# A change to a kernel

A Trainium2 kernel in raw Bass. Each change is traced through the code before it is run; then its result is given, and at the end why.

## The inputs

From the reference program:

~~~python
kernel_name = 'mk_gnn_resnorm_d4_gnn_r16_7f1e6d'
~~~

The reference program's inputs, by name, type and shape:

~~~text
x: float32 [3125, 256]
src: int32 [103125]
dst: int32 [103125]
edge_type_32: int32 [103125]
edge_weight: float32 [103125]
edge_weight1: float32 [103125, 1]
node_vec: float32 [3125]
L0_gnn_Wq: float32 [256, 256]
L0_gnn_bq: float32 [256]
L0_gnn_Wk: float32 [256, 256]
L0_gnn_bk: float32 [256]
L0_gnn_Wv: float32 [256, 256]
L0_gnn_bv: float32 [256]
L0_gnn_Wskip: float32 [256, 256]
L0_gnn_bskip: float32 [256]
L0_gnn_gamma: float32 [256]
L0_gnn_beta: float32 [256]
L1_gnn_bases: float32 [8, 256, 256]
L1_gnn_w_comp: float32 [32, 8]
L2_gnn_fc1_w: float32 [256, 256]
L2_gnn_attn_l1: float32 [8, 32]
L2_gnn_attn_r1: float32 [8, 32]
L2_gnn_bias1: float32 [256]
L2_gnn_fc2_w: float32 [256, 256]
L2_gnn_attn_l2: float32 [1, 256]
L2_gnn_attn_r2: float32 [1, 256]
L2_gnn_bias2: float32 [256]
L2_gnn_wb0: float32 [256, 256]
L2_gnn_bb0: float32 [256]
L2_gnn_wb1: float32 [256, 512]
L2_gnn_bb1: float32 [256]
L3_gnn_gat_w: float32 [256, 256]
L3_gnn_gat_a_src: float32 [4, 64]
L3_gnn_gat_a_tgt: float32 [4, 64]
L3_gnn_gat_b: float32 [256]
L3_gnn_ln_local_g: float32 [256]
L3_gnn_ln_local_b: float32 [256]
L3_gnn_ln_global_g: float32 [256]
L3_gnn_ln_global_b: float32 [256]
L3_gnn_ln2_g: float32 [256]
L3_gnn_ln2_b: float32 [256]
L3_gnn_in_proj_w: float32 [512, 256]
L3_gnn_conv_w: float32 [256, 4]
L3_gnn_conv_b: float32 [256]
L3_gnn_x_proj_w: float32 [48, 256]
L3_gnn_dt_proj_w: float32 [256, 16]
L3_gnn_dt_proj_b: float32 [256]
L3_gnn_A_log: float32 [256, 16]
L3_gnn_D_param: float32 [256]
L3_gnn_out_proj_w: float32 [256, 256]
L3_gnn_wl: float32 [256, 256]
L3_gnn_wg: float32 [256, 256]
L3_gnn_ff1_w: float32 [512, 256]
L3_gnn_ff1_b: float32 [512]
L3_gnn_ff2_w: float32 [256, 512]
L3_gnn_ff2_b: float32 [256]
~~~

## The kernel

This version passes the check below. Parts that the changes do not touch are left out, as marked.

~~~python
from contextlib import ExitStack
import concourse.bass as bass
from concourse import mybir
F32 = mybir.dt.float32
I32 = mybir.dt.int32
BF16 = mybir.dt.bfloat16
ALU = mybir.AluOpType
ACT = mybir.ActivationFunctionType
X = mybir.AxisListType.X
P = 128
N = 3125
E = 103125
F = 256
T = (N + P - 1) // P
NP = T * P
RELS = 32
BASES = 8
EP = 125
EC = E // EP
HIST_HI, HIST_LO = 50, 64
HB = 32
EC_PAD = 832
S = 8
# ... lines 24 to 27 left out
WORDS = 5
META = WORDS * S
# ... lines 30 to 35 stand in the diff
    def __init__(self, eng, sem, base=0):
        self.eng, self.sem, self.base, self.n = eng, sem, base, 0
    def add(self, ins):
        ins.then_inc(self.sem, 1)
        self.n += 1
    def wait(self):
        self.eng.wait_ge(self.sem, self.base + self.n)
    def do(self, ins):
        self.add(ins)
        self.wait()
def new_steps(eng, sem):
    eng.sem_clear(sem)
    return Steps(eng, sem)
# ... lines 49 to 54 left out
def on_all(vec, n=P):
    return rows_of(vec).to_broadcast([n, vec.shape[0]])
def prime(pool, dr, spare, sem):
    pool.dma_start(spare[:], dr["info"][0:1, :]).then_inc(sem, 16)
def tile_loop(nc, eng, first, end):
    return nc.Fori(first, end, engines=(eng.engine,), head_slot={eng.engine: 0})
# ... lines 61 to 63 left out
def count_edges(nc, io, dr, runs, runs_stored):
    with ExitStack() as ctx:
        def sb(name, shape, dt=F32):
            return ctx.enter_context(nc.sbuf_tensor(name, shape, dt))
        names = ["e_pads", "e_loaded", "e_iota", "e_steps", "e_casts", "e_hot0", "e_hot1", "e_summed0", "e_summed1",
                 "e_zeroed", "e_hist", "e_counts", "e_packed", "e_runs", "e_stored"]
        sems = {n[2:]: nc.alloc_semaphore(n) for n in names}
# ... lines 71 to 81 left out
        iota = sb("e_io", [EP, HIST_LO], BF16)
# ... lines 83 to 95 left out
                sp.dma_start(tile[:, 0:EC], rows).then_inc(sems["loaded"], 16)
                sp.dma_start(tile[0:EP - 1, EC:W], rows[1:EP, 0:RUN]).then_inc(sems["loaded"], 16)
# ... lines 98 to 109 left out
            nc.gpsimd.iota(iota_i[:], [[1, HIST_LO]], base=0, channel_multiplier=0).then_inc(sems["iota"], 1)
        @block.vector
        def _(v):
            st = Steps(v, sems["steps"])
# ... lines 114 to 116 left out
            v.wait_ge(sems["iota"], 1)
            st.do(nc.vector.tensor_copy(iota[:], iota_i[:]))
            v.wait_ge(sems["loaded"], 16 * 7)
# ... lines 120 to 142 left out
            act.wait_ge(sems["loaded"], 16 * 7)
# ... lines 144 to 160 left out
            pe.wait_ge(sems["steps"], 1)
# ... lines 162 to 175 left out
def order_nodes(nc, io, dr, runs_stored):
    with ExitStack() as ctx:
        def sb(name, shape, dt=F32):
            return ctx.enter_context(nc.sbuf_tensor(name, shape, dt))
        names = ["n_pad", "n_degrees", "n_loaded", "n_iota", "n_steps", "n_starts", "n_stored", "n_reloaded", "n_keys",
                 "n_keys_stored", "n_info", "n_scattered", "n_limits", "n_signs", "n_placed"]
        sems = {n[2:]: nc.alloc_semaphore(n) for n in names}
        deg_all = sb("n_degall", [P, NP])
        junk = sb("n_junk", [P, NP], BF16)
# ... lines 185 to 187 left out
        deg, start, key, nv = (sb("n_" + k, [P, T]) for k in ("deg", "start", "key", "nv"))
# ... lines 189 to 192 left out
        info = sb("n_infosb", [P, T, 4], I32)
        cnt = sb("n_cnt", [P, 4])
        lane_i, col_i = sb("n_lanei", [P, 1], I32), sb("n_coli", [P, P], I32)
        lane, col, tri = sb("n_lane", [P, 1]), sb("n_col", [P, P]), sb("n_tri", [P, P])
# ... lines 197 to 216 left out
                sp.wait_ge(sems["keys"], 1)
                sp.dma_start(dr["keys"].rearrange(by_col, p=P), key[:]).then_inc(sems["keys_stored"], 16)
# ... lines 219 to 223 left out
        def _(pool):
            nc.gpsimd.memset(nv[:], 1.0e30).then_inc(sems["pad"], 1)
            nc.gpsimd.iota(lane_i[:], [[0, 1]], base=0, channel_multiplier=1).then_inc(sems["iota"], 1)
            nc.gpsimd.iota(col_i[:], [[1, P]], base=0, channel_multiplier=0).then_inc(sems["iota"], 1)
            nc.gpsimd.iota(node_i[:], [[P, T]], base=0, channel_multiplier=1).then_inc(sems["iota"], 1)
            pool.wait_ge(sems["info"], 4)
            for t in range(T):
                pool.wait_ge(sems["placed"], t + 1)
                pool.indirect_dma_start(out=dr["info"], in_=info[:, t, :], in_offset=None,
                                        out_offset=bass.IndirectOffsetOnAxis(ap=place[:, t:t + 1], axis=0)
# ... lines 234 to 236 left out
        def _(v):
            st = Steps(v, sems["steps"])
            v.wait_ge(sems["iota"], 3)
# ... lines 240 to 247 left out
            v.wait_ge(sems["loaded"], 16 * 4)
            st.do(v.tensor_tensor_scan(cum[:], row[:], zero[:], 0.0, ALU.add, ALU.add))
            v.tensor_tensor(cum[:], cum[:], row[:], ALU.subtract).then_inc(sems["starts"], 1)
            v.tensor_tensor(key[:], key[:], nv[:], ALU.add).then_inc(sems["keys"], 1)
            def others(t):
                own = deg[:, t:t + 1]
                lo, hi = t * P, (t + 1) * P
                if t:
                    st.add(v.tensor_scalar(junk[:, 0:lo], deg_all[:, 0:lo], own, 0.0, ALU.is_ge, ALU.add,
                                           accum_out=cnt[:, 0:1]))
                else:
                    st.add(v.memset(cnt[:, 0:1], 0.0))
                if t < T - 1:
                    st.add(v.tensor_scalar(junk[:, hi:NP], deg_all[:, hi:NP], own, 0.0, ALU.is_gt, ALU.add,
                                           accum_out=cnt[:, 1:2]))
                else:
                    st.add(v.memset(cnt[:, 1:2], 0.0))
            def own_tile(t):
                own = deg[:, t:t + 1]
                block_of = deg_all[:, t * P:(t + 1) * P]
                st.do(v.tensor_scalar(junk[:, 0:P], block_of, own, 0.0, ALU.is_gt, ALU.add, accum_out=cnt[:, 2:3]))
                st.do(v.scalar_tensor_tensor(junk[:, 0:P], block_of, own, tri[:], ALU.is_equal, ALU.mult,
                                             accum_out=cnt[:, 3:4]))
            def rank(t):
                own_tile(t)
                if by_act(t):
                    v.wait_ge(sems["signs"], acts(t + 1))
                    st.do(v.scalar_tensor_tensor(cnt[:, 0:1], signs[:, t, 0:1], float(NP - P), signs[:, t, 1:2],
# ... lines 276 to 278 left out
                else:
                    others(t)
                    st.wait()
                    st.do(v.tensor_reduce(total[:], cnt[:, 0:4], X, ALU.add))
# ... lines 283 to 286 left out
            v.tensor_copy(info[:, :, 0], node_i[:]).then_inc(sems["info"], 1)
# ... lines 288 to 295 stand in the diff
        def _(act):
            act.wait_ge(sems["degrees"], 32)
            act.wait_ge(sems["limits"], 2)
            for t in range(T):
                if by_act(t):
# ... lines 301 to 303 left out
                    for k, (lo, hi, limit) in enumerate(((0, t * P, at_least), ((t + 1) * P, NP, above))):
                        if lo < hi:
                            act.activation(sign[turn % 2][:, lo:hi], deg_all[:, lo:hi], ACT.Sign, bias=limit[:, t:t + 1],
                                           accum_out=signs[:, t, k:k + 1]).then_inc(sems["signs"], 1)
    finish(nc, list(sems.values()))
def fetch_nodes(nc, io, dr, kp, pr):
    with ExitStack() as ctx:
        def sb(name, shape, dt=F32):
            return ctx.enter_context(nc.sbuf_tensor(name, shape, dt))
        names = ["f_loaded", "f_steps", "f_zero", "f_pad", "f_iota"]
        sems = {n[2:]: nc.alloc_semaphore(n) for n in names}
        first = sb("f_first", [1, T], I32)
        tile_i, tile_no = sb("f_tilei", [1, T], I32), sb("f_tileno", [1, T])
        per_i = sb("f_per", [1, 3, T], I32)
        per = sb("f_perf", [1, 3, T])
# ... lines 319 to 326 left out
        def _(sp):
            with nc.allow_non_contiguous_dma(reason="records of four words"):
                sp.dma_start(kp["info"][:], dr["info"].rearrange("(t p) w -> p t w", p=P)).then_inc(sems["loaded"], 16)
                sp.dma_start(first[:], dr["info"].rearrange("(t p) w -> p w t", p=P)[0:1, 2, :]
                             ).then_inc(sems["loaded"], 16)
            sp.wait_ge(sems["loaded"], 32)
        @block.gpsimd
        def _(pool):
            nc.gpsimd.iota(i1[:], [[1, P]], base=0, channel_multiplier=0).then_inc(sems["iota"], 1)
            nc.gpsimd.iota(i2[:], [[0, 1]], base=0, channel_multiplier=1).then_inc(sems["iota"], 1)
            nc.gpsimd.iota(i3[:], [[1, S]], base=0, channel_multiplier=0).then_inc(sems["iota"], 1)
            nc.gpsimd.iota(tile_i[:], [[1, T]], base=1, channel_multiplier=0).then_inc(sems["iota"], 1)
# ... lines 339 to 352 left out
            st = Steps(v, sems["steps"])
# ... lines 354 to 357 left out
            v.wait_ge(sems["iota"], 4)
# ... lines 359 to 364 left out
            v.wait_ge(sems["loaded"], 32)
# ... lines 366 to 406 left out
def build_slots(nc, io, dr, kp, pr):
    with ExitStack() as ctx:
        def sb(name, shape, dt=F32):
            return ctx.enter_context(nc.sbuf_tensor(name, shape, dt))
# ... lines 411 to 413 left out
        sems = {n[2:]: nc.alloc_semaphore(n) for n in names}
        x_in = [nc.alloc_semaphore(f"b_x{t}") for t in range(T)]
# ... lines 416 to 426 left out
        xt = [[sb(f"p_xt{k}{j}", [P, 2, P]) for j in range(2)] for k in range(2)]
# ... lines 428 to 432 left out
        PER = 11
# ... lines 434 to 443 left out
            st = Steps(v, sems["steps"])
# ... lines 445 to 448 left out
                v.tensor_scalar(starts[k][:], kp["info"][:, :, 1], float(k * RUN), None, ALU.add
                                ).then_inc(sems["tables"], 1)
            st.add(v.tensor_scalar(edge[:], kp["info"][:, :, 1], float(W), None, ALU.add))
# ... lines 452 to 481 left out
                v.wait_ge(sems["made"], 2 * t + 1)
# ... lines 483 to 485 left out
                v.wait_ge(sems["made"], 2 * t + 2)
# ... lines 487 to 584 left out
                        pe.wait_ge(sems["xt"], 2 * (t - 2) + k + 1)
# ... lines 586 to 591 left out
                    pe.wait_ge(sems["xt"], 2 * t + k + 1)
# ... lines 593 to 609 left out
                        act.wait_ge(sems["made"], 2 * (t - 2) + k + 1)
                    act.wait_ge(sems["turned"], 2 * t + k + 1)
                    act.activation(xt[k][j][:], ps_t[k][j], ACT.Copy).then_inc(sems["xt"], 1)
# ... lines 613 to 620 left out
    finish(nc, [*sems.values(), *x_in, pr["loaded"]])
# ... lines 622 to 639 left out
    v.tensor_scalar(small[:, 8:9], small[:, 7:8], EPS, None, ALU.add).then_inc(sems["variance"], 1)
def normal_apply(v, st, sems, small, out, src, n, gain=None, offset=None):
    v.wait_ge(sems["root"], n)
# ... lines 643 to 650 left out
    act.wait_ge(sems["variance"], n)
    act.activation(small[:, 9:10], small[:, 8:9], ACT.Sqrt).then_inc(sems["root"], 1)
# ... lines 653 to 685 left out
        self.before, self.pairs = code >> TAIL_BITS, count >> 1
# ... lines 687 to 703 left out
        self.pairs, self.tail = later >> 1, later & 1
# ... lines 705 to 727 left out
def visit(eng, kp, t, chunk, in_first=None):
# ... lines 729 to 749 left out
        def sb(name, shape, dt=F32):
            return ctx.enter_context(nc.sbuf_tensor(f"{layer}_{name}", shape, dt))
        def sem(name):
            s = nc.alloc_semaphore(f"{layer}_{name}")
            all_sems.append(s)
            return s
# ... lines 756 to 758 left out
        begun, folded = sem("begun"), sem("folded")
        pace, steps, logits_ready, probs_ready = sem("pace"), sem("steps"), sem("logits_ready"), sem("probs_ready")
        loaded, rows_ready, written, xt_ready = sem("loaded"), sem("rows_ready"), sem("written"), sem("xt_ready")
        turned, made, pre_gelu, gelu_done = sem("turned"), sem("made"), sem("pre_gelu"), sem("gelu_done")
        new_x, ended, summed, added = sem("new_x"), sem("ended"), sem("summed"), sem("added")
        probs_in = sem("probs_in")
        sems = {"stats": sem("stats"), "variance": sem("variance"), "root": sem("root")}
# ... lines 766 to 779 left out
            own = sb("own", [P, 8])
        logit, logit2 = sb("logit", [P, S + 1, h]), sb("logit2", [P, S, h])
        prob = ps_prob[:, 0:(S + 1) * h].rearrange("p (s h) -> p s h", h=h)
        top, new_top, den, part = (sb(n, [P, h]) for n in ("top", "newtop", "den", "part"))
# ... lines 784 to 791 left out
        xt, ht = sb("xt", [P, 2, P]), sb("ht", [P, 2, P])
        stage = sb("stage", [P, F + HN])
        node = sb("node", [P, 2], I32)
# ... lines 795 to 956 left out
                st.add(v.tensor_copy(node[:, 0:1], kp["info"][:, bass.ds(t, 1), 0]))
# ... lines 958 to 978 left out
            def tile(t, first):
                w = Visit(v, kp, t)
                st = new_steps(v, steps)
                st.add(v.memset(top[:], LOW))
                st.add(v.tensor_copy(own[:] if layer == "conv" else own[:, 0:H],
                                     tile_of(kp["a"], t) if layer == "conv" else
                                     kp["er"][:, bass.ds(t, 1), 0:H].rearrange("p a h -> p (a h)")))
                st.wait()
                v.sem_inc(begun, 1)
                logits(st, w, 0, 0)
                if not first:
                    n = st.n
                    end_tile(st, t - 1, w.chunks)
                    v.sem_inc(ended, 1)
                    assert st.n - n == END, (layer, 2, st.n - n)
                if not pe_sums:
                    st.do(v.memset(den[:], 0.0))
                weigh(st, w, 0, 0)
                if not first:
                    finish_tile(st, t - 1, 0)
                logits(st, w, 0, 1)
                if not first:
                    finish_tile(st, t - 1, 1)
                weigh(st, w, 0, 1)
                if not first:
                    finish_tile(st, t - 1, 2)
                done = PRO if first else TILE
                assert st.n == done + 2 * PER, (layer, 3, st.n, done, PER)
                def chunk(w, a, b):
                    st = new_steps(v, steps)
                    logits(st, w, a, b)
                    weigh(st, w, a, b)
                    assert st.n == PER, (layer, 0, st.n)
                    v.sem_inc(ended, 1)
                v.sem_inc(ended, 1)
                with v.If(w.pairs > 1):
                    with v.Fori(1, w.pairs) as a:
                        chunk(w, a, 0)
                        chunk(w, a, 1)
                with v.If(w.tail > 0):
                    chunk(w, w.pairs, TAIL_BUF)
# ... lines 1020 to 1133 left out
def count_pairs(nc, dr, kp):
    G, HALF = P // D8, P // D8 // 2
    with ExitStack() as ctx:
        def sb(name, shape, dt=F32):
            return ctx.enter_context(nc.sbuf_tensor("c_" + name, shape, dt))
        names = ["iota", "made_iota", "record_in", "turned", "taken", "steps", "hot0", "hot1", "summed0", "summed1",
                 "counted", "freed", "stored0", "stored1", "pace"]
        sems = {n: nc.alloc_semaphore("c_" + n) for n in names}
# ... lines 1142 to 1145 left out
        number, base = sb("number", [P, STRETCH], BF16), sb("base", [P, 1])
        part_i = sb("parti", [P, G], I32)
        rest, key = sb("rest", [P, G, 2], BF16), sb("key", [P, G, 2], BF16)
# ... lines 1149 to 1170 left out
                sp.wait_ge(sems["turned"], r)
# ... lines 1172 to 1174 left out
            nc.gpsimd.iota(number_i[:], [[1, STRETCH]], base=0, channel_multiplier=0).then_inc(sems["iota"], 1)
            nc.gpsimd.iota(lane_i[:], [[0, 1]], base=0, channel_multiplier=1).then_inc(sems["iota"], 1)
        @block.vector
        def _(v):
            st = Steps(v, sems["steps"])
            st.add(v.memset(zero[:], 0.0))
            st.add(v.memset(tiny[:], TINY))
            v.wait_ge(sems["iota"], 2)
# ... lines 1183 to 1187 left out
                st = new_steps(v, sems["steps"])
                v.wait_ge(sems["turned"], r + 1)
# ... lines 1190 to 1219 left out
                             ).then_inc(sems["turned"], 1)
# ... lines 1221 to 1251 left out
        def _(act):
            act.sem_inc(sems["freed"], COUNT_BANKS)
            act.wait_ge(sems["made_iota"], 1)
            def store(t):
                act.wait_ge(sems["freed"], COUNT_BANKS * (t + 2))
                act.dma_start(dr["pairs"][t].rearrange("(g d) (m r) -> (d m) g r", d=D8, r=STRETCH),
# ... lines 1258 to 1271 left out
def dense_layer(nc, io, dr, kp):
# ... lines 1273 to 1280 left out
    with ExitStack() as ctx:
        def sb(name, shape, dt=F32):
# ... lines 1283 to 1289 stand in the diff
        vec = {n: sb("v_" + n, [P, w]) for n, w in (("L2_gnn_bias2", F), ("L3_gnn_gat_a_src", F),
# ... lines 1291 to 1294 left out
        el_row, el_low = sb("elrow", [P, NP]), sb("ellow", [P, NP])
        er_part = sb("erpart", [P, T])
        diag = [sb(f"diag{k}", [P, P]) for k in range(2)]
        pairs = [sb(f"pairs{k}", [P, NP]) for k in range(2)]
        logit = [sb(f"logit{k}", [P, NP]) for k in range(2)]
        room = kp["b"][:].rearrange("p t f -> p (t f)")
        weight = [room[:, k * NP:(k + 1) * NP] for k in range(2)]
        flipped = sb("flipped", [P, NP])
        top, lift = ([sb(f"{n}{k}", [P, 1]) for k in range(2)] for n in ("top", "lift"))
        minus_half = sb("minushalf", [P, 1])
        part, tmp = sb("part", [P, 1]), sb("tmp", [P, F])
# ... lines 1306 to 1309 left out
        xt = sb("xt", [P, 2, P])
# ... lines 1311 to 1318 left out
        def _(sp):
            sp.dma_start(table[:], dr["gat2"].rearrange("(h p) w -> p h w", p=P)).then_inc(sems["table_in"], 16)
            for n in vec:
                flat = io[n] if len(io[n].shape) == 1 else io[n].rearrange("a b -> (a b)")
                sp.dma_start(vec[n][:, 0:F], on_all(flat)).then_inc(sems["loaded"], 16)
            sp.dma_start(w_gat[:, :, 0:F], halves(io["gat"])).then_inc(sems["loaded"], 16)
            for t in range(T):
                if t > 1:
                    sp.wait_ge(sems["masked"], t - 1)
                sp.dma_start(pairs[t % 2][:], dr["pairs"][t]).then_inc(pairs_in[t % 2], 16)
        @block.gpsimd
        def _(pool):
            def scatter(t):
                k = t % 3
                pool.wait_ge(sems["rows_ready"], t + 1)
                pool.indirect_dma_start(out=dr["gat3"], in_=stage[k][:], in_offset=None,
                                        out_offset=bass.IndirectOffsetOnAxis(ap=kp["info"][:, t, 0:1], axis=0)
                                        ).then_inc(written[k], 16)
# ... lines 1337 to 1342 stand in the diff
            def base(t):
# ... lines 1344 to 1346 left out
                nc.gpsimd.tensor_tensor(a, a, vec["L2_gnn_bias2"][:], ALU.add).then_inc(sems["based"], 1)
            def root(t):
                pool.wait_ge(sems["variance"], t + 1)
                st.do(nc.gpsimd.tensor_scalar(small[t % 2][:, 9:10], small[t % 2][:, 7:8], EPS, None, ALU.add))
                nc.gpsimd.tensor_tensor(small[t % 2][:, 8:9], small[t % 2][:, 9:10], minus_half[:], ALU.pow
                                        ).then_inc(sems["root"], 1)
# ... lines 1353 to 1358 stand in the diff
                if t + 2 < T:
                    base(t + 2)
# ... lines 1361 to 1364 left out
        def _(v):
            st = Steps(v, sems["steps"])
# ... lines 1367 to 1376 left out
            v.wait_ge(sems["loaded"], 16 * LOADS)
            for k in range(2):
                for i, name in enumerate(("L3_gnn_gat_a_src", "L3_gnn_gat_a_tgt")):
                    st.do(v.tensor_tensor(tmp[:], w_gat[:, k, 0:F], vec[name][:, 0:F], ALU.mult))
                    st.do(v.tensor_reduce(w_gat[:, k, F + i * HN:F + (i + 1) * HN],
                                          tmp[:].rearrange("p (h d) -> p h d", h=HN), X, ALU.add))
            v.sem_inc(sems["folded"], 1)
            v.wait_ge(sems["el_kept"], 2 * GROUPS)
            def mask(t):
                z, x = logit[t % 2], pairs[t % 2]
# ... lines 1387 to 1401 left out
                v.wait_ge(sems["based"], t + 1)
# ... lines 1403 to 1406 left out
                v.sem_inc(sems["variance"], 1)
            def new_rows(t):
                k = t % 2
                if t > 2:
                    v.wait_ge(sems["rows_ready"], t - 2)
                    v.wait_ge(written[t % 3], 32 * (t // 3))
                v.wait_ge(sems["root"], t + 1)
                st.do(v.tensor_scalar(cur[t % 3][:], out[k][:], small[k][:, 6:7], small[k][:, 8:9], ALU.subtract, ALU.mult))
                v.sem_inc(sems["new_x"], 1)
# ... lines 1416 to 1425 left out
        def _(act):
            def keep_el(g):
                first, end = part_of(g)
# ... lines 1429 to 1441 left out
            def keep_group(t, g):
                first, end = part_of(g)
# ... lines 1444 to 1450 left out
                act.wait_ge(sems["turned"], t + 1)
                act.activation(xt[:], ps_t, ACT.Copy).then_inc(sems["xt"], 1)
# ... lines 1453 to 1476 left out
        def _(pe):
# ... lines 1478 to 1486 left out
            def flip(n):
                t, g = n // GROUPS, n % GROUPS
                first, end = part_of(g)
# ... lines 1490 to 1497 left out
            def sum_group(n):
                t, g = n // GROUPS, n % GROUPS
                first, end = part_of(g)
# ... lines 1501 to 1503 left out
                for h in range(first, end):
# ... lines 1505 to 1507 left out
            def turn_rows(t):
                pe.wait_ge(sems["new_x"], t + 1)
                transposed(pe, ps_t, cur[t % 3], ident).then_inc(sems["turned"], 1)
            def project(t):
                pe.wait_ge(sems["xt"], t + 1)
                if t:
                    pe.wait_ge(sems["rows_ready"], t)
                product(pe, ps_row, xt, w_gat).then_inc(sems["made"], 1)
# ... lines 1516 to 1531 left out
    return normal_apply(v, st, sems, small, out, src, sems["roots_before"] + sems["roots_asked"], gain, offset)
# ... lines 1533 to 1538 stand in the diff
        def sem(name):
            s = nc.alloc_semaphore("rel_" + name)
            all_sems.append(s)
            return s
        all_sems = []
        indexed, gathered, spread, released = (
            [sem(f"{n}{b}") for b in range(3)] for n in ("indexed", "gathered", "spread", "released"))
        loaded, iota_made, zeroed, cleared = sem("loaded"), sem("iota"), sem("zeroed"), sem("cleared")
        record_in, record_taken = sem("record_in"), sem("record_taken")
        record_turned, decoded = sem("record_turned"), sem("decoded")
        hot_turned, hot_in, weights_made, weighed = sem("hot_turned"), sem("hot_in"), sem("weights_made"), sem("weighed")
# ... lines 1550 to 1555 stand in the diff
        record, words = sb("record", [C, J, 3 * S]), sb("words", [C, 3, P])
        coming, norm = sb("coming", [P, C], I32), sb("norm", [P, C])
# ... lines 1558 to 1564 left out
        spares = [sb(f"spare{b}", [1, 4], I32) for b in range(4)]
        small, out, cur, tmp = sb("small", [P, 12]), sb("out", [P, F]), sb("cur", [P, F]), sb("tmp", [P, F])
# ... lines 1567 to 1575 stand in the diff
        ps_hot = bank[5][:].rearrange("p (i c) -> p i c", i=4)
        ps_made, weight = bank[6][:, 0:C * BASES], bank[6][:, C * BASES:2 * C * BASES]
        ps_end = bank[7]
# ... lines 1579 to 1592 stand in the diff
                             io["L1_gnn_w_comp"]).then_inc(loaded, 16)
            def load_record(r):
                sp.dma_start(record[:], dr["slots"][bass.ds(r * 2, 2) if not isinstance(r, int) else slice(0, 2)
                                                    ].rearrange("k (g d) w -> (k g) d w", d=J)[:, :, 2 * S:5 * S]
                             ).then_inc(record_in, 16)
# ... lines 1598 to 1613 stand in the diff
            limit = pool.to_reg(NP - 1)
            def gather(w, a, b):
# ... lines 1616 to 1619 left out
                for g in range(S):
                    pool.indirect_dma_start(
                        out=rows[b][:, g, :], out_offset=None, in_=dr["x1"],
                        in_offset=bass.IndirectOffsetOnAxis(ap=index[b][:, g:g + 1], axis=0),
                        bounds_check=limit, oob_is_err=False).then_inc(gathered[b], 16)
            def scatter(t):
                pool.wait_ge(rows_ready, t + 2)
                pool.sem_inc(pace, 1)
                pool.indirect_dma_start(out=dr["gat1"], in_=stage[:], in_offset=None,
                                        out_offset=bass.IndirectOffsetOnAxis(ap=node[:, 0:1], axis=0)
# ... lines 1630 to 1644 left out
        def _(v):
            st = Steps(v, steps)
# ... lines 1647 to 1657 stand in the diff
                v.wait_ge(record_turned, r + 2)
                v.wait_ge(hot_turned, r + 1)
# ... lines 1660 to 1665 left out
                v.tensor_tensor(hot[:], over_dims(ps_record[:, 2, :], RELS), over_slots(kind_no[:], C), ALU.is_equal
# ... lines 1667 to 1683 left out
            def node_sums(st, t):
                v.wait_ge(summed, t + 1)
# ... lines 1686 to 1728 stand in the diff
                decode(w.records + a + 1)
                hand_index(0, 0, w.uses(a, 0))
# ... lines 1731 to 1739 stand in the diff
                with v.If(w.tail > 0):
                    tail(w)
# ... lines 1742 to 1746 left out
            for k in range(2):
                for i, name in enumerate((left, right)):
                    st.do(v.tensor_tensor(tmp[:], fc1[:, k, 0:F], name[:], ALU.mult))
# ... lines 1750 to 1767 stand in the diff
            def take_record(r):
# ... lines 1769 to 1785 left out
            def finish_tile(t):
                root_of(act, sems, small, t + 1)
                act.wait_ge(turned, t + 1)
                act.activation(xt[:], ps_t, ACT.Copy).then_inc(xt_ready, 1)
                act.activation(tile_of(kp["x"], t), cur[:], ACT.Copy)
                act.wait_ge(made, t + 1)
                act.wait_ge(written, 16 + 16 * t)
                act.activation(stage[:], ps_end[:, 0:F + HN], ACT.Copy)
                act.activation(kp["er"][:, bass.ds(t, 1), 0:HN].rearrange("p a h -> p (a h)"),
                               ps_end[:, F + HN:wide], ACT.Copy).then_inc(rows_ready, 1)
            def tile(t, before):
                w = Visit(act, kp, t)
                take_record(w.records + 1)
                if before is not None:
                    take_sums(before, w.before, w.tails)
                take_hot(w.records + 1)
                if before is not None:
                    finish_tile(before)
                with act.If(w.pairs > 1):
                    with act.Fori(1, w.pairs) as a:
                        take_record(w.records + a + 1)
                        take_hot(w.records + a + 1)
                with act.If(w.tail > 0):
                    take_record(w.records + w.pairs + 1)
                    take_hot(w.records + w.pairs + 1)
# ... lines 1811 to 1819 left out
        def _(pe):
# ... lines 1821 to 1872 left out
            def pair(w, a, t=None, before=None):
                r = w.records + a
                turn_record(r + 1)
                if before is not None:
                    apply_bases(before, 0)
                add_chunk(w, a, 0, t)
                if before is not None:
                    apply_bases(before, 1)
                turn_hot(r + 1)
                pe.wait_ge(spread[1], w.uses(a, 1) + 1)
                make_weights(r + 1)
                add_chunk(w, a, 1)
                if before is not None:
                    finish_tile(before)
# ... lines 1887 to 1892 left out
            def tile(t, before):
                w = Visit(pe, kp, t)
                pair(w, 0, t, before)
                with pe.If(w.pairs > 1):
                    with pe.Fori(1, w.pairs) as a:
                        pair(w, a)
                with pe.If(w.tail > 0):
                    tail(w)
# ... lines 1901 to 1912 left out
def attend_and_scan(nc, io, dr, kp):
    H, D, NS, R = 4, F // 4, 16, 16
    width = F + H
    with ExitStack() as ctx:
        def sb(name, shape, dt=F32):
            return ctx.enter_context(nc.sbuf_tensor("m_" + name, shape, dt))
        def sem(name):
            s = nc.alloc_semaphore("m_" + name)
            all_sems.append(s)
            return s
# ... lines 1923 to 1939 left out
        acc, own = sb("acc", [P, F]), sb("own", [P, 8])
        logit, logit2 = sb("logit", [P, S + 1, H]), sb("logit2", [P, S, H])
        top, new_top, den, part = (sb(n, [P, H]) for n in ("top", "newtop", "den", "part"))
# ... lines 1943 to 1948 left out
        cv, one = sb("cv", [P, 2, P]), sb("one", [P, 1])
# ... lines 1950 to 2075 left out
            def tile(t, has_front, ahead):
                w = Stay(pe, kp, t)
                if has_front:
                    front(t + 1)
                sum_slots(w, 0, FIRST_BUF)
                sum_states(t, has_front)
                if ahead:
                    project(t + 2)
                sum_slots(w, 0, SECOND)
                flow_out(t)
                stay(pe, w, sum_slots)
# ... lines 2087 to 2158 left out
            def tile(t, has_front, ahead):
                w = Stay(act, kp, t)
                if ahead:
                    load_rows(t + 2)
                exp(w, 0, FIRST_BUF)
                if has_front:
                    keep_dbc(t + 1)
                    write_bc(t + 1)
                decay(t)
                if has_front:
                    soft(t + 1)
                exp(w, 0, SECOND)
                if has_front:
                    spread_bc(t + 1)
                if ahead:
                    turn(t + 2)
                    gates(t + 2)
                store(t)
                stay(act, w, exp)
# ... lines 2178 to 2293 left out
            def tile(t, front, ahead, before):
                w = Stay(v, kp, t)
                g = new_steps(v, g_steps)
                g.add(v.memset(den[:], 0.0))
                g.add(v.memset(top[:], LOW))
                g.add(v.tensor_copy(own[:, 0:H], kp["er"][:, bass.ds(t, 1), 0:H].rearrange("p a h -> p (a h)")))
                g.wait()
                v.sem_inc(begun, 1)
                assert g.n == G_PRO
                logits(g, w, 0, FIRST_BUF)
                weigh(g, w, 0, FIRST_BUF, before)
                st = new_steps(v, sems["steps"])
                scan(st, t, 0)
                outflow(st, t, 0)
                scan(st, t, 1)
                outflow(st, t, 1)
                logits(g, w, 0, SECOND)
                weigh(g, w, 0, SECOND)
                assert g.n == G_PRO + 2 * G_PER - 1, g.n
                if front:
                    front_soft_out(st, t + 1)
                if ahead:
                    front_conv(st, t + 2)
                finish_y(st, t)
                assert not front or st.n == PER - (0 if ahead else CONV), ("scan", "PER", st.n)
                def chunk(w, j, b):
                    g = new_steps(v, g_steps)
                    logits(g, w, j, b)
                    weigh(g, w, j, b)
                    assert g.n == G_PER, g.n
                    v.sem_inc(begun, 1)
                stay(v, w, chunk)
                g = new_steps(v, g_steps)
                g.add(v.tensor_copy(tile_of(kp["den"], t), den[:]))
                g.add(v.tensor_copy(tile_of(kp["top"], t), top[:]))
                g.wait()
                v.sem_inc(begun, 1)
# ... lines 2331 to 2345 left out
def join(nc, io, dr, kp, result):
# ... lines 2347 to 2349 left out
    with ExitStack() as ctx:
        def sb(name, shape, dt=F32):
            return ctx.enter_context(nc.sbuf_tensor("j_" + name, shape, dt))
# ... lines 2353 to 2500 left out
        def _(v):
# ... lines 2502 to 2557 left out
            def out_rows(st, i, n):
                tiles = bass.ds(i * B, B)
# ... lines 2560 to 2565 left out
                st.add(v.tensor_copy(node[:], kp["info"][:, tiles, 0]))
                normalise(st, n + 2, o, h, done="out_ready")
            both_sides(st, 0, 0)
            with tile_loop(nc, v, 0, T // B - 1) as i:
                st = new_steps(v, sems["steps"])
# ... lines 2571 to 2573 left out
            st = new_steps(v, sems["steps"])
# ... lines 2575 to 2577 left out
def network(nc, io, result):
    def scratch(name, shape, dt=F32):
        return nc.dram_tensor("scratch_" + name, shape, dt).ap()
    dr = {
        "indeg": scratch("indeg", (NP,)), "outdeg": scratch("outdeg", (NP,)), "starts": scratch("starts", (NP,)),
        "keys": scratch("keys", (NP,)), "info": scratch("info", (NP, 4), I32),
        "runs": scratch("runs", (E, 2 * RUN), I32), "slots": scratch("slots", (CHUNKS_MAX + 6, P, META)),
        "kv": scratch("kv", (NP, 2 * F)), "x1": scratch("x1", (NP, F)),
# ... lines 2586 to 2592 stand in the diff
        runs_stored = nc.alloc_semaphore("runs_stored")
# ... lines 2594 to 2596 left out
    with ExitStack() as ctx:
        def sb(name, shape, dt=F32):
            return ctx.enter_context(nc.sbuf_tensor("k_" + name, shape, dt))
        kp = {
            "info": sb("info", [P, T, 4], I32), "x": sb("x", [P, T, F]), "a": sb("a", [P, T, F]),
# ... lines 2602 to 2607 left out
        with ExitStack() as projections:
            def held(name, shape):
                return projections.enter_context(nc.sbuf_tensor("p_" + name, shape, F32))
            pr = {"x": held("xall", [P, T, F]), "w": held("w", [P, 2, 4 * F]), "bias": held("bias", [P, 4 * F]),
                  "loaded": nc.alloc_semaphore("p_loaded")}
# ... lines 2613 to 2653 left out
~~~

## The check

Each version is built for the chip and then run in the instruction-level simulator with its race detector on. The run must end, and the outputs must be finite and agree with the reference within bounds. A version can fail by a data race, a semaphore race, a deadlock, NaN or inf, wrong values, a read of memory that it has not written, or a refusal by the build. The simulator fills memory that was never written with NaN and refuses most reads of bytes that still belong to an earlier tile.

## Change 1, to the kernel above

~~~diff
--- before.py
+++ after.py
@@ -30,6 +30,7 @@
 CHUNKS_MAX = 2 * ((E + E // P + (RUN - 1) * T) // RUN + T + 1)
 FAR = 1.0e6
 LOW = -1.0e30
+PAST = 3.0e38
 EPS = 1e-5
 assert E == EP * EC and HIST_HI * HIST_LO == NP and EC_PAD % (2 * HB) == 0
 class Steps:
@@ -288,8 +289,7 @@
             v.wait_ge(sems["reloaded"], 16)
             v.tensor_copy(info[:, :, 1], start[:]).then_inc(sems["info"], 1)
             v.tensor_copy(info[:, :, 2], deg[:]).then_inc(sems["info"], 1)
-            v.wait_ge(sems["keys"], 1)
-            v.tensor_copy(info[:, :, 3].bitcast(F32), key[:]).then_inc(sems["info"], 1)
+            v.memset(info[:, :, 3], 0).then_inc(sems["info"], 1)
             for t in range(4, T):
                 rank(t)
         @block.scalar
@@ -1283,7 +1283,7 @@
             return ctx.enter_context(nc.sbuf_tensor("d_" + name, shape, dt))
         names = ["loaded", "table_in", "steps", "diag", "spread", "el_kept", "pairs_in0", "pairs_in1", "base_steps",
                  "masked", "topped", "weights0", "weights1", "flipped", "kept", "group_sum", "sum_taken",
-                 "new_x", "turned", "xt", "made", "rows_ready", "written0", "written1", "written2", "folded", "based", "variance", "root"]
+                 "new_x", "turned", "xt", "made", "rows_ready", "written0", "written1", "written2", "ranked", "folded", "based", "variance", "root"]
         sems = {n: nc.alloc_semaphore("d_" + n) for n in names}
         pairs_in, weights = ([sems[f"{n}{k}"] for k in range(2)] for n in ("pairs_in", "weights"))
         written = [sems[f"written{k}"] for k in range(3)]
@@ -1337,6 +1337,10 @@
                 pool.indirect_dma_start(out=dr["scan_x"], in_=cur[k][:], in_offset=None,
                                         out_offset=bass.IndirectOffsetOnAxis(ap=kp["info"][:, t, 3:4], axis=0)
                                         ).then_inc(written[k], 16)
+            for t in range(T):
+                pool.indirect_dma_start(out=kp["info"][:, t, 3:4], out_offset=None, in_=dr["ranks"],
+                                        in_offset=bass.IndirectOffsetOnAxis(ap=kp["info"][:, t, 0:1], axis=0),
+                                        bounds_check=NP - 1, oob_is_err=False).then_inc(sems["ranked"], 16)
             st = Steps(pool, sems["base_steps"])
             st.do(nc.gpsimd.memset(minus_half[:], -0.5))
             pool.wait_ge(sems["loaded"], 16 * LOADS)
@@ -1353,6 +1357,7 @@
             base(0)
             base(1)
             root(0)
+            pool.wait_ge(sems["ranked"], 16 * T)
             for t in range(T):
                 if t + 1 < T:
                     root(t + 1)
@@ -1533,6 +1538,7 @@
 def relation_layer(nc, io, dr, kp):
     J, C = P // S, 2 * S
     HN, wide = 8, F + 16
+    OTHERS = NP - P
     with ExitStack() as ctx:
         def sb(name, shape, dt=F32):
             return ctx.enter_context(nc.sbuf_tensor("rel_" + name, shape, dt))
@@ -1550,6 +1556,7 @@
         taken, summed, steps, folded = sem("taken"), sem("summed"), sem("steps"), sem("folded")
         new_x, turned, xt_ready, made = sem("new_x"), sem("turned"), sem("xt_ready"), sem("made")
         rows_ready, written, pace, pace_pe = sem("rows_ready"), sem("written"), sem("pace"), sem("pace_pe")
+        ends_set, ranked, ranks_stored = sem("ends_set"), sem("ranked"), sem("ranks_stored")
         sems = {"stats": sem("stats"), "variance": sem("variance"), "root": sem("root")}
         bases = sb("bases", [P, BASES, 2, F])
         comp = sb("comp", [P, 4 * BASES])
@@ -1567,9 +1574,11 @@
         left, right = sb("left", [P, F]), sb("right", [P, F])
         fc1 = sb("fc1", [P, 2, wide])
         xt, stage, node = sb("xt", [P, 2, P]), sb("stage", [P, F + HN]), sb("node", [P, 2], I32)
-        key_all, node_all = sb("keyall", [P, NP]), sb("nodeall", [P, NP], I32)
-        behind, junk = sb("behind", [P, NP], BF16), sb("junk", [P, NP], BF16)
-        mine, tally = sb("mine", [P, 2]), sb("tally", [P, 2])
+        keys = sb("keys", [P, OTHERS + NP + OTHERS])
+        key_own, ranks = sb("keyown", [P, T]), sb("ranks", [P, T], I32)
+        junk = sb("junk", [P, OTHERS], BF16)
+        no_i, no, tri = sb("noi", [P, P + 1], I32), sb("no", [P, P + 1]), sb("tri", [P, P])
+        mine, tally = sb("mine", [P, 1]), sb("tally", [P, 4])
         bank = [ctx.enter_context(nc.psum_tensor(f"rel_ps{k}", [P, 512], F32)) for k in range(8)]
         ps_sums = bank[0:4]
         ps_record = bank[4][:, 0:3 * C].rearrange("p (w c) -> p w c", w=3)
@@ -1579,14 +1588,14 @@
         ps_t = ps_end[:, 0:F].rearrange("p (k c) -> p k c", k=2)
         as_heads = "p (h d) -> p h d"
         LOADS = 4 + BASES + 4
-        START, END = 13, 12
+        START, END = 15, 12
         block = ctx.enter_context(nc.Block())
         @block.sync
         def _(sp):
             for tile, name in ((left, "L2_gnn_attn_l1"), (right, "L2_gnn_attn_r1")):
                 sp.dma_start(tile[:], on_all(io[name].rearrange("a b -> (a b)"))).then_inc(loaded, 16)
             sp.dma_start(fc1[:, :, 0:F], halves(io["fc1"])).then_inc(loaded, 16)
-            sp.dma_start(key_all[:], on_all(dr["keys"])).then_inc(loaded, 16)
+            sp.dma_start(keys[:, OTHERS:OTHERS + NP], on_all(dr["keys"])).then_inc(loaded, 16)
             sp.wait_ge(cleared, 1)
             for i in range(4):
                 sp.dma_start(comp[i * RELS:(i + 1) * RELS, i * BASES:(i + 1) * BASES],
@@ -1598,16 +1607,23 @@
             load_record(0)
             for b in range(BASES):
                 sp.dma_start(bases[:, b, :, :], halves(io["L1_gnn_bases"][b])).then_inc(loaded, 16)
+            with nc.allow_non_contiguous_dma(reason="one word per node"):
+                sp.dma_start(key_own[:], dr["keys"].rearrange("(t p) -> p t", p=P)).then_inc(ranks_stored, 16)
             last = sp.value_load(kp["sched"][0:1, RECORDS, T:T + 1], min_val=1, max_val=CHUNKS_MAX // 2)
             with tile_loop(nc, sp, 1, last + 1) as r:
                 sp.wait_ge(record_taken, r)
                 load_record(r)
+            sp.wait_ge(ranked, T)
+            with nc.allow_non_contiguous_dma(reason="one word per node"):
+                sp.dma_start(dr["ranks"].rearrange("(t p) a -> p (t a)", p=P), ranks[:]).then_inc(ranks_stored, 16)
+            sp.wait_ge(ranks_stored, 32)
         @block.gpsimd
         def _(pool):
             nc.gpsimd.iota(lane_i[:], [[0, 1]], base=0, channel_multiplier=1).then_inc(iota_made, 1)
             nc.gpsimd.iota(kind_i[:], [[1, RELS]], base=0, channel_multiplier=0).then_inc(iota_made, 1)
             nc.gpsimd.iota(node_i[:], [[1, J]], base=0, channel_multiplier=0).then_inc(iota_made, 1)
-            nc.gpsimd.iota(node_all[:], [[1, NP]], base=0, channel_multiplier=0).then_inc(iota_made, 1)
+            nc.gpsimd.iota(no_i[:, 0:P], [[1, P]], base=0, channel_multiplier=0).then_inc(iota_made, 1)
+            nc.gpsimd.iota(no_i[:, P:P + 1], [[0, 1]], base=0, channel_multiplier=1).then_inc(iota_made, 1)
             prime(pool, dr, spares[3], written)
             for b in range(3):
                 prime(pool, dr, spares[b], gathered[b])
@@ -1647,11 +1663,13 @@
             v.memset(comp[:], 0.0).then_inc(cleared, 1)
             for b in range(3):
                 v.memset(rows[b][:], 0.0).then_inc(zeroed, 1)
-            v.wait_ge(iota_made, 4)
+            v.wait_ge(iota_made, 5)
             st.add(v.tensor_scalar(lane_i[:], lane_i[:], 3, None, ALU.logical_shift_right))
             st.add(v.tensor_copy(kind_no[:], kind_i[:]))
             st.add(v.tensor_copy(node_no[:], node_i[:]))
+            st.add(v.tensor_copy(no[:], no_i[:]))
             st.wait()
+            st.add(v.tensor_scalar(tri[:], no[:, 0:P], no[:, P:P + 1], None, ALU.is_lt))
             st.do(v.tensor_copy(lane[:], lane_i[:]))
             st.do(v.tensor_scalar(mask[:], node_no[:], lane[:], None, ALU.is_equal))
             def decode(r):
@@ -1686,43 +1704,49 @@
                 st.do(v.scalar_tensor_tensor(out[:], ps_end[:, 0:F], 0.0, tile_of(kp["x"], t), ALU.max, ALU.add))
                 normal_stats(v, st, sems, small, out[:])
             def rank_key(st, t, place):
+                first = OTHERS + t * P
+                own = keys[:, bass.ds(first, P)]
                 if place == 0:
-                    st.add(v.tensor_copy(mine[:, 0:1], kp["info"][:, bass.ds(t, 1), 3].bitcast(F32)))
-                    st.do(v.tensor_copy(mine[:, 1:2], kp["info"][:, bass.ds(t, 1), 0]))
-                    st.add(v.tensor_scalar(behind[:], node_all[:], mine[:, 1:2], None, ALU.is_gt))
+                    st.do(v.tensor_copy(mine[:], key_own[:, bass.ds(t, 1)]))
+                    st.add(v.tensor_scalar(junk[:], keys[:, bass.ds(first - OTHERS, OTHERS)], mine[:], 0.0, ALU.is_le,
+                                           ALU.add, accum_out=tally[:, 0:1]))
                 elif place == 1:
-                    st.add(v.tensor_scalar(junk[:], key_all[:], mine[:, 0:1], -1.0, ALU.is_le, ALU.add,
-                                           accum_out=tally[:, 0:1]))
+                    st.add(v.tensor_scalar(junk[:], keys[:, bass.ds(first + P, OTHERS)], mine[:], 0.0, ALU.is_lt,
+                                           ALU.add, accum_out=tally[:, 1:2]))
                 else:
-                    st.do(v.scalar_tensor_tensor(junk[:], key_all[:], mine[:, 0:1], behind[:], ALU.is_equal, ALU.mult,
-                                                 accum_out=tally[:, 1:2]))
-                    st.do(v.tensor_tensor(kp["info"][:, bass.ds(t, 1), 3], tally[:, 0:1], tally[:, 1:2], ALU.subtract))
+                    st.do(v.tensor_scalar(junk[:, 0:P], own, mine[:], 0.0, ALU.is_lt, ALU.add,
+                                          accum_out=tally[:, 2:3]))
+                    st.do(v.scalar_tensor_tensor(junk[:, 0:P], own, mine[:], tri[:], ALU.is_equal, ALU.mult,
+                                                 accum_out=tally[:, 3:4]))
+                    st.do(v.tensor_reduce(mine[:], tally[:], X, ALU.add))
+                    v.tensor_copy(ranks[:, bass.ds(t, 1)], mine[:]).then_inc(ranked, 1)
+                    v.wait_ge(ranked, t + 1)
             def new_rows(st, t):
                 v.wait_ge(written, 16 + 16 * t)
-                st.add(v.tensor_copy(node[:, 0:1], mine[:, 1:2]))
+                st.add(v.tensor_copy(node[:, 0:1], kp["info"][:, bass.ds(t, 1), 0]))
                 v.wait_ge(rows_ready, t + 1)
                 st.do(normal_apply(v, st, sems, small, cur[:], out[:], t + 1))
                 v.sem_inc(new_x, 1)
-            def pair(w, a, t=None):
+            def pair(w, a, st=None, t=None, before=None):
                 r = w.records + a
-                st = new_steps(v, steps) if t is not None else None
                 spread_out(w, a, 0)
                 decode(r + 1)
                 hand_index(0, 0, w.uses(a, 0) + 1)
                 hand_index(TAIL_BUF, 0, w.tails)
                 spread_out(w, a, 1)
+                if before is not None:
+                    node_sums(st, before)
                 if t is not None:
-                    node_sums(st, t)
                     rank_key(st, t, 0)
                 weigh(r + 1)
                 if t is not None:
                     rank_key(st, t, 1)
-                    new_rows(st, t)
+                if before is not None:
+                    new_rows(st, before)
                 hand_index(1, 1, w.uses(a, 1) + 1)
                 if t is not None:
                     st.wait()
                     rank_key(st, t, 2)
-                    assert st.n == END, st.n
             def tail(w):
                 a = w.pairs
                 spread_out(w, a, TAIL_BUF)
@@ -1731,9 +1755,9 @@
                 hand_index(1, 1, w.uses(a, 1))
                 weigh(w.records + a + 1)
                 hand_index(TAIL_BUF, 0, w.tails + 1)
-            def tile(t, before):
+            def tile(st, t, before):
                 w = Visit(v, kp, t)
-                pair(w, 0, before)
+                pair(w, 0, st, t, before)
                 with v.If(w.pairs > 1):
                     with v.Fori(1, w.pairs) as a:
                         pair(w, a)
@@ -1750,18 +1774,20 @@
                     st.do(v.tensor_reduce(fc1[:, k, F + i * HN:F + (i + 1) * HN],
                                           tmp[:].rearrange(as_heads, h=HN), X, ALU.add))
             v.sem_inc(folded, 1)
+            for part in (keys[:, 0:OTHERS], keys[:, OTHERS + NP:]):
+                v.memset(part, PAST).then_inc(ends_set, 1)
             assert st.n == START, st.n
             weigh(0)
-            tile(0, None)
+            v.wait_ge(ends_set, 2)
+            v.wait_ge(ranks_stored, 16)
+            tile(st, 0, None)
             with tile_loop(nc, v, 1, T) as t:
-                tile(t, t - 1)
+                st = new_steps(v, steps)
+                tile(st, t, t - 1)
+                assert st.n == END, st.n
             st = new_steps(v, steps)
             node_sums(st, T - 1)
-            rank_key(st, T - 1, 0)
-            rank_key(st, T - 1, 1)
             new_rows(st, T - 1)
-            st.wait()
-            rank_key(st, T - 1, 2)
         @block.scalar
         def _(act):
             act.sem_inc(rows_ready, 1)
@@ -2586,7 +2612,7 @@
         "gat1": scratch("gat1", (NP, F + 8)), "gat2": scratch("gat2", (NP, F + 1)),
         "gat3": scratch("gat3", (NP, F + 4)), "scan_x": scratch("scan_x", (NP, F)),
         "scan_y": scratch("scan_y", (NP, F)), "bc": scratch("bc", (32, P)),
-        "pairs": scratch("pairs", (T, P, NP)),
+        "pairs": scratch("pairs", (T, P, NP)), "ranks": scratch("ranks", (NP, 1), I32),
     }
     with ExitStack() as ctx:
         runs = ctx.enter_context(nc.sbuf_tensor("e_runs_sb", [EP, EC, 2 * RUN], I32))
~~~

### Trace

1. Hunks in order.
- `PAST = 3.0e38` is added.
- `order_nodes`: the wait on `keys` and the key copy into `info[:, :, 3]` become a memset of 0 that still increments `info`.
- `dense_layer`: semaphore `ranked`, T indirect gathers from `dr["ranks"]` into `kp["info"][:, t, 3:4]`, and a pool wait for 16*T.
- `relation_layer`: `OTHERS`, three semaphores, and buffers `keys`, `key_own`, `ranks`, `junk`, `no_i`, `no`, `tri`, `mine`, `tally`. START goes from 13 to 15. The key load now goes to `keys` and `key_own` is loaded. Ranks are stored by sp. Two iotas replace one. `rank_key` is rewritten, and `pair` and `tile` take `st, t, before`. The first tile now ranks itself and the epilogue ranks nothing.
- `network`: DRAM `ranks` (NP, 1), int32.

2. `order_nodes`. Pool waits `sems["info"], 4`. The increments are column 0, column 1, column 2 and the memset: 4. sp still waits `keys` 1 before reading `key`, so the removed vector wait guarded only the removed copy. Column 3 is written before the scatter, so `dr["info"]` has no unwritten word. This closes.

3. Window arithmetic. T = 25, NP = 3200, OTHERS = 3072, `keys` is 9344 columns. For t = 0, `first` = 3072: the earlier window is 0..3071 (all PAST), own is 3072..3199, later is 3200..6271, exactly the other nodes. For t = 12, `first` = 4608: earlier is 1536..4607, later is 4736..7807, whose real part ends at 6271. For t = 24, `first` = 6144: earlier is 3072..6143, later is 6272..9343, the buffer's end. No access is out of bounds. Pad keys near 1e30 stay below PAST, so PAST never satisfies `is_le` or `is_lt`.

4. Do the ranks equal the old ones? Old: keys <= mine, minus 1, minus equal keys with a higher node. That is lesser keys plus equal keys of lower nodes. New: earlier tiles count `is_le`, later tiles `is_lt`, own tile `is_lt` plus equal where `tri` is 1. `tri[p, c]` = c < p, from `no[:, 0:P]` and `no[:, P:P + 1]`. The four tallies sum to the same number. `key_own` is indexed `(t p)` and `ranks` is stored by `(t p)`, both by node number. The dense gather indexes by `kp["info"][:, t, 0:1]`, the node number. Values match, and integers up to 3200 are exact in fp32.

5. Counts. START gains `no` and `tri`: 13 + 2 = 15. Iotas are lane, kind, node and two into `no_i`: 5, matching the wait. `rank_key` formerly added 3 + 1 + 2 = 6 steps to END; now it adds 2 + 1 + 3 = 6, so 12 stands. LOADS is unchanged, as the key load only changed its destination.

6. Semaphores. The `key_own` load brings `ranks_stored` to 16 and v waits 16. The rank store is issued only after `ranked` reaches T, and the first increment of `ranked` follows v's wait, so the second 16 cannot meet v's wait. sp waits 32 before leaving. `ranked` gets one increment per tile for t = 0..24, so 25 arrive; sp is past its record loop by then. Is there a cycle? v needs only records that sp has already loaded, so none is seen. `new_steps` at t = 1 clears after tile 0's last `st.do`, which waits the full count, so no step increment is in flight.

7. Ends. Both memsets increment `ends_set` and v waits 2 before `tile(st, 0, None)`. `key_own` is covered by the 16. The `keys` load belongs to `loaded`; the vector wait on it stands among left-out lines and is not guessed.

8. Dense gathers. All 25 use one semaphore, and the wait is for the whole 400, not an intermediate value; the Trainium skill page on DMA says only the full count means all data landed. They write word 3 and read word 0, so they do not overlap. The wait precedes the `for t` loop with the scatters. Issuing from pool is legal for indirect DMA.

9. Space. Old: 12800 + 12800 + 6400 + 6400 + 16 = 38416 bytes. New: 37376 + 100 + 100 + 6144 + 516 + 516 + 512 + 4 + 16 = 45284. Growth is 6868 bytes; the total cannot be formed from the printed lines.

10. Hazards inside `rank_key`. Place 0 ends with `st.add(v.tensor_scalar(junk[:], keys[...], ... accum_out=tally[:, 0:1]))`. Place 1 issues `st.add(v.tensor_scalar(junk[:], ... accum_out=tally[:, 1:2]))`. Both write all 3072 columns of `junk`. Is anything between them? In `pair` the lines are `rank_key(st, t, 0)`, `weigh(r + 1)`, `rank_key(st, t, 1)`. `st.add` only increments `steps`; the next wait on `steps` comes in `new_rows` or at `st.wait()`, after both writes. The old version wrote `behind[:]` at place 0 and `junk[:]` at place 1, so no bytes were shared.

11. Could `weigh` order them? It takes no `st`. Its body is left out. The printed PE chain for `weights_made` is `turn_hot`, `spread[1]`, `make_weights`, whose vector inputs come from `decode` and `spread_out`, both issued before place 0. That chain does not cover the first `junk` write. A self-wait inside `weigh` cannot be excluded.

12. Is same-engine write-after-write a matter here? The Trainium skill's VectorE page says the pipeline drain is not a data-visibility fence and that a semaphore is one thing that removes the stale read; it measures read-after-write only. The kernel's style bears on it: `own_tile` uses `st.do` between two ops sharing only `junk[:, 0:P]`, and place 2 does the same. `others` uses `st.add` twice on disjoint halves `0:lo` and `hi:NP`. The scalar engine alternates `sign[turn % 2]`, an output nobody in the printed code reads. Each fits a rule that rewriting the same bytes wants a wait. The place 0 and place 1 pair breaks that pattern at t = 0 and on every later tile.

13. Rest of `rank_key`. `st.wait()` precedes place 2; the reduce waits for all tallies; the copy to `ranks` is waited by `ranked, t + 1` before `mine` is rewritten. `node` is now copied from `kp["info"]`, which nobody writes in this layer. These close.

14. Weighing. Values, counts, windows and semaphores hold. The remaining fault is the double write of `junk` with no printed wait between, met first in tile 0. It rests on the detector treating same-engine overwrites as unordered and on `weigh` holding no self-wait. The forecast is a data race, with a pass as the strong alternative.

Verdict before the run: it fails with a data race (chance of passing: 45 in 100).

### Result

The version failed with a data race.

~~~text
RaceCondition: Single-core race (core 0)
WRITE(rel_junk) without proper synchronization with prior op WRITE(rel_junk) which is DVE instruction #2902, but this WRITE is only synchronized with DVE instructions through #2901.
Prior Instruction I-10152 : DVE TensorScalarPtr wait:S[rel_steps]>=16 out=[dt.bfloat16@rel_junk_set:[[3072, 128], [1, 3072]], dt.float32@rel_tally_set:[[4, 128], [1, 1]]] in=[dt.float32@rel_keys_set:[[9344, 128], [1, 3072]], dt.float32@rel_mine_set:[[1, 128], [1, 1]], 0] op0=AluOpType.is_le reverse0=False op1=AluOpType.add reverse1=False apply_transpose=False is_tensor_scalar_addr=False is_scalar_tensor_tensor=False is_tensor_tensor_scan=False negate_second_output=False  update:S[rel_steps]++1
Current Instruction I-10155 : DVE TensorScalarPtr out=[dt.bfloat16@rel_junk_set:[[3072, 128], [1, 3072]], dt.float32@rel_tally_set+1:[[4, 128], [1, 1]]] in=[dt.float32@rel_keys_set+3200:[[9344, 128], [1, 3072]], dt.float32@rel_mine_set:[[1, 128], [1, 1]], 0] op0=AluOpType.is_lt reverse0=False op1=AluOpType.add reverse1=False apply_transpose=False is_tensor_scalar_addr=False is_scalar_tensor_tensor=False is_tensor_tensor_scan=False negate_second_output=False  update:S[rel_steps]++1
~~~

## Trying a fix

Step 10 found this fault: prior I-10152 is place 0's `is_le` write of `rel_junk`, current I-10155 is place 1's `is_lt` write. DVE instruction #2902 is unwaited, because waits reach only #2901. Place 1 needs `st.wait()`, which takes no space and adds no step.

~~~diff
--- before.py
+++ after.py
@@ -1712,4 +1712,5 @@
                                            ALU.add, accum_out=tally[:, 0:1]))
                 elif place == 1:
+                    st.wait()
                     st.add(v.tensor_scalar(junk[:], keys[:, bass.ds(first + P, OTHERS)], mine[:], 0.0, ALU.is_lt,
                                            ALU.add, accum_out=tally[:, 1:2]))
~~~

The wait counts the increment of place 0's write, 17 in tile 0, so the second write of `junk` is ordered after it in every tile. A wait leaves `st.n`, START and END unchanged and depends only on vector work already issued, so no cycle arises. Place 2 already has waits. What remains is a fault hidden later, such as in the dense gathers of `ranks`, which this run may not have reached. Chance of passing: 83 in 100.

The patched version passed the check.

The run confirms that the wait cures the overwrite of `junk`, and that nothing it hid fails the check; the patched version was not run on a chip. "Place 1 needs `st.wait()`" is too strict: `st.do` at place 0, or a second scratch buffer, would also separate the writes. No other printed place shows the slip.

## Why change 1 failed

The deciding rule comes from the message: under the check, a later Vector write to the same bytes must stand behind a wait or an explicit drain that covers the earlier one, even though both run on the Vector engine. In the passing kernel, place 0 wrote `behind[:]` and place 1 wrote `junk[:]`, so the pair shared no bytes.

On a chip the values should be unharmed (not run): no printed line reads `junk`, the two sums go to `tally[:, 0:1]` and `tally[:, 1:2]`, and `st.wait()` precedes place 2. The VectorE page measures stale reads after writes, and there is no such read here.

The trace in hindsight. The forecast was right, and by the true cause. Step 10 decided it, and step 12 supported it through the `st.do` between the two ops of `own_tile`.

Step 6 has a false reason: "v needs only records that sp has already loaded". Records from 1 on are loaded in sp's loop while v works. Its "sp is past its record loop by then" is also unsupported: the 25th increment comes in the first pair of tile 24, and later records of that tile may still be loading. The cycle is absent because that loop waits only for `record_taken`, and the wait on `ranked` comes after it.

Step 11 rested on the left-out body of `weigh`, and step 7 on a left-out wait. The first result settles that `weigh` does not order the pair, and that the checker counts a same-engine overwrite. The pass of the patched version shows that the left-out wait of step 7 holds under the check, and that the space of step 9 suffices. Step 9's 38416, 45284 and 6868 recount correctly.

To carry over. When a change makes two Vector ops write the same bytes, check that a wait or an explicit drain that covers the first write stands before the second, even if nothing reads those bytes.
